# Two residual layer-normalised graph layers with listed sparse rows, dense fallback

A Trainium2 kernel in Tile, and a series of changes to it. Each change is traced through the code, then its result is given.

The kernel loads `adj` in 16 row blocks, marks which rows are nonzero in each 64-column window, and ranks them into four lists of up to 128 row numbers per window. The first six chunks of layer 0 use dense matmuls against `Y`; the other ten, and both hops of layer 1, gather listed rows with indirect DMAs from GpSimd and multiply them by compacted weights `rct` and `rc`. `next_job` keeps the previous chunk's gathered weights and starts the next chunk's gathers, with `rr_d` holding transposed and plain column blocks of `adj` side by side for chunks 6 to 15. Scratch views are carved out of `rc`, `rct` and `stage` before their final contents arrive, `Y` is reused after its contents are stored, and Tile orders reuse from the written order of accesses. If the lists miss any entry, `over` is set and a dense path under `tc.If(many == 1)` recomputes the output.

## The reference

~~~python
import numpy as np
import jax
import jax.numpy as jnp
def _softmax(x, axis=-1):
    return jax.nn.softmax(x, axis=axis)
def _gelu(x):
    return jax.nn.gelu(x, approximate=True)
def _silu(x):
    return jax.nn.silu(x)
def _sigmoid(x):
    return jax.nn.sigmoid(x)
def _layernorm(x, axis=-1, eps=1e-5):
    m = jnp.mean(x, axis=axis, keepdims=True)
    v = jnp.var(x, axis=axis, keepdims=True)
    return (x - m) / jnp.sqrt(v + eps)
def _scatter_add(tgt, idx, src, axis=0):
    return tgt.at[idx].add(src)
def _segment_sum(src, seg, n):
    return jax.ops.segment_sum(src, seg, n)
kernel_name = 'mk_adj_resnorm_d2_adj_128_c1771d'
def setup_inputs(seed: int = 0):
    np.random.seed(seed)
    _w = jnp.asarray
    def _rec_inputs():
        import jax
        import jax.numpy as jnp
        _gk = jax.random.key(seed)
        x = -0.0005207 + 1.001 * jax.random.normal(jax.random.fold_in(_gk, 1), (8, 2048, 128), jnp.float32)
        _a = jax.random.bernoulli(jax.random.fold_in(_gk, 2), 0.00195312, (2048, 2048))
        _a = jnp.logical_or(_a, jnp.swapaxes(_a, -1, -2))
        _a = jnp.logical_or(_a, jnp.eye(2048, dtype=bool))
        _af = _a.astype(jnp.float32)
        _af = _af * jax.random.uniform(jax.random.fold_in(_gk, 3), (2048, 2048), jnp.float32, 0.05, 5.22011)
        adj = _af
        return x, adj
    x, adj = _rec_inputs()
    def _L0_gnn_setup():
        import jax, jax.numpy as jnp
        import numpy as np
        B, N, D, OUT = (8, 2048, 128, 128)
        key = jax.random.key(seed)
        k1, k2, k3, k4, k5, k6 = jax.random.split(key, 6)
        stdv = 1.0 / np.sqrt(OUT)
        inputs = jax.random.normal(k1, (B, N, D), dtype=jnp.float32)
        relation = jax.random.normal(k2, (N, N), dtype=jnp.float32)
        gl = 1.0 / np.sqrt(2 * D + 1)
        g_w = jax.random.uniform(k3, (2 * D + 1,), minval=-gl, maxval=gl, dtype=jnp.float32)
        g_b = jax.random.uniform(k4, (), minval=-gl, maxval=gl, dtype=jnp.float32)
        weight = jax.random.uniform(k5, (D, OUT), minval=-stdv, maxval=stdv, dtype=jnp.float32)
        bias = jax.random.uniform(k6, (OUT,), minval=-stdv, maxval=stdv, dtype=jnp.float32)
        return {'inputs': inputs, 'relation': relation, 'g_w': g_w, 'g_b': g_b, 'weight': weight, 'bias': bias}
    _L0_gnn_all = _L0_gnn_setup()
    _L0_gnn_in = {k: v for k, v in _L0_gnn_all.items() if k in ('g_w', 'g_b', 'weight', 'bias', )}
    del _L0_gnn_all
    def _L1_gnn_setup():
        import jax, jax.numpy as jnp
        import numpy as np
        B, N, F_IN, F_OUT, ORDERS = (32, 2048, 128, 128, 2)
        NUM_MATRICES = 2 * ORDERS + 1
        def _cheb_hops(x0, A, orders):
            hops = []
            x1 = jnp.einsum('bnf,nw->bwf', x0, A)
            hops.append(x1)
            xk_1, xk_2 = (x1, x0)
            for _ in range(2, orders + 1):
                x2 = 2.0 * jnp.einsum('bnf,nw->bwf', xk_1, A) - xk_2
                hops.append(x2)
                xk_1, xk_2 = (x2, xk_1)
            return hops
        key = jax.random.key(seed)
        k1, k2, k3, k4, k5 = jax.random.split(key, 5)
        X = jax.random.normal(k1, (B, N, F_IN), dtype=jnp.float32)
        A1 = jax.random.uniform(k2, (N, N), dtype=jnp.float32) * (2.0 / N)
        A2 = jax.random.uniform(k3, (N, N), dtype=jnp.float32) * (2.0 / N)
        stdv = 1.0 / np.sqrt(F_OUT)
        Theta1 = jax.random.uniform(k4, (F_IN * NUM_MATRICES, F_OUT), dtype=jnp.float32, minval=-stdv, maxval=stdv)
        bias = jax.random.uniform(k5, (F_OUT,), dtype=jnp.float32, minval=-stdv, maxval=stdv)
        return {'X': X, 'A1': A1, 'A2': A2, 'Theta1': Theta1, 'bias': bias}
    _L1_gnn_all = _L1_gnn_setup()
    _L1_gnn_in = {k: v for k, v in _L1_gnn_all.items() if k in ('Theta1', 'bias', )}
    del _L1_gnn_all
    return {
        "x": x,
        "adj": adj,
        "L0_gnn_g_w": _L0_gnn_in["g_w"],
        "L0_gnn_g_b": _L0_gnn_in["g_b"],
        "L0_gnn_weight": _L0_gnn_in["weight"],
        "L0_gnn_bias": _L0_gnn_in["bias"],
        "L1_gnn_Theta1": _L1_gnn_in["Theta1"],
        "L1_gnn_bias": _L1_gnn_in["bias"],
    }
def reference(x, adj, L0_gnn_g_w, L0_gnn_g_b, L0_gnn_weight, L0_gnn_bias, L1_gnn_Theta1, L1_gnn_bias):
    import jax
    import jax.numpy as jnp
    def _L0_gnn_ref(inputs, relation, g_w, g_b, weight, bias):
        import jax, jax.numpy as jnp
        import numpy as np
        B, N, D, OUT = (8, 2048, 128, 128)
        b, n, d = inputs.shape
        w_j = g_w[:d]
        w_i = g_w[d:2 * d]
        w_r = g_w[2 * d]
        sj = inputs @ w_j
        si = inputs @ w_i
        res = si[:, :, None] + sj[:, None, :] + relation[None] * w_r + g_b
        agg = jnp.einsum('bij,bjd->bid', res, inputs)
        return agg @ weight + bias
    def _L1_gnn_ref(X, A1, A2, Theta1, bias):
        import jax, jax.numpy as jnp
        import numpy as np
        B, N, F_IN, F_OUT, ORDERS = (32, 2048, 128, 128, 2)
        NUM_MATRICES = 2 * ORDERS + 1
        def _cheb_hops(x0, A, orders):
            hops = []
            x1 = jnp.einsum('bnf,nw->bwf', x0, A)
            hops.append(x1)
            xk_1, xk_2 = (x1, x0)
            for _ in range(2, orders + 1):
                x2 = 2.0 * jnp.einsum('bnf,nw->bwf', xk_1, A) - xk_2
                hops.append(x2)
                xk_1, xk_2 = (x2, xk_1)
            return hops
        xs = [X] + _cheb_hops(X, A1, ORDERS) + _cheb_hops(X, A2, ORDERS)
        x = jnp.stack(xs, axis=2)
        b, n = (X.shape[0], X.shape[1])
        x = x.reshape(b, n, -1)
        out = jax.nn.relu(x @ Theta1 + bias)
        return out
    x = _layernorm(x + _L0_gnn_ref(x, adj, L0_gnn_g_w, L0_gnn_g_b, L0_gnn_weight, L0_gnn_bias), axis=-1)
    x = _layernorm(x + _L1_gnn_ref(x, adj, adj, L1_gnn_Theta1, L1_gnn_bias), axis=-1)
    return x
~~~

## The kernel

This version passes the check below.

~~~python
from contextlib import ExitStack
import concourse.bass as bass
import concourse.tile as tile
from concourse import mybir
from concourse.masks import make_identity
from concourse._compat import with_exitstack
F32 = mybir.dt.float32
I32 = mybir.dt.int32
AF = mybir.ActivationFunctionType
ALU = mybir.AluOpType
AX = mybir.AxisListType
EPS = 1e-5
@with_exitstack
def kernel_body(
    ctx: ExitStack,
    tc: tile.TileContext,
    x: bass.AP,
    adj: bass.AP,
    g_w: bass.AP,
    g_b: bass.AP,
    weight: bass.AP,
    bias0: bass.AP,
    theta: bass.AP,
    bias1: bass.AP,
    out: bass.AP,
):
    nc = tc.nc
    P = 128
    B, N, D = x.shape
    NC = N // P
    NG = NC // 4
    HB = B // 2
    BD = B * D
    TW = 64
    NW = N // TW
    KL = 4
    ND = 6
    PAD = 40000
    assert D == P and B == 8 and NW == 32
    y0_d = nc.dram_tensor("y0_d", (N, BD), F32).ap()
    rr_d = nc.dram_tensor("rr_d", (NC - ND, N, 2, P), F32).ap()
    u_d = nc.dram_tensor("u_d", (N, BD), F32).ap()
    y_d = nc.dram_tensor("y_d", (N, BD), F32).ap()
    xt_d = nc.dram_tensor("xt_d", (ND, P, BD), F32).ap()
    x1_d = nc.dram_tensor("x1_d", (N, BD), F32).ap()
    const = ctx.enter_context(tc.tile_pool(name="const", bufs=1))
    keep = ctx.enter_context(tc.tile_pool(name="keep", bufs=1))
    ypool = ctx.enter_context(tc.tile_pool(name="ypool", bufs=1))
    w4 = ctx.enter_context(tc.tile_pool(name="w4", bufs=5))
    w8 = ctx.enter_context(tc.tile_pool(name="w8", bufs=4))
    trp = ctx.enter_context(tc.tile_pool(name="trp", bufs=3))
    small = ctx.enter_context(tc.tile_pool(name="small", bufs=2))
    p_acc = ctx.enter_context(tc.tile_pool(name="p_acc", bufs=1, space=bass.MemoryType.PSUM))
    p_tr = ctx.enter_context(tc.tile_pool(name="p_tr", bufs=2, space=bass.MemoryType.PSUM))
    p_sm = ctx.enter_context(tc.tile_pool(name="p_sm", bufs=2, space=bass.MemoryType.PSUM))
    rc = keep.tile([P, NW, KL, TW], F32, name="rc")
    rct = keep.tile([P, NW - 2 * ND, KL, TW], F32, name="rct")
    idx = keep.tile([P, KL * NW], I32, name="idx")
    idr = keep.tile([P, KL * NW], I32, name="idr")
    idt = keep.tile([P, KL * NW], I32, name="idt")
    has = keep.tile([P, KL * NW], F32, name="has")
    over = keep.tile([1, 1], I32, name="over")
    Y = [ypool.tile([P, B, D], F32, name=f"Y{c}", tag=f"Y{c}") for c in range(NC)]
    stage = [keep.tile([P, 2 * KL * P], F32, name=f"stage{n}") for n in range(4)]
    bank = [p_acc.tile([P, HB, D], F32, name=f"acc{n}", tag=f"acc{n}") for n in range(4)]
    def rows4(name):
        return w4.tile([P, B, D], F32, name=name, tag="w4")
    def rows8(name, shape):
        return w8.tile(shape, F32, name=name, tag="w8")
    def flat(t):
        return t.rearrange("p b f -> p (b f)")
    ident = const.tile([P, P], F32)
    make_identity(nc, ident)
    w_sb = const.tile([P, D], F32)
    nc.scalar.dma_start(out=w_sb, in_=weight)
    wr = const.tile([P, 1], F32)
    nc.scalar.dma_start(out=wr, in_=g_w[2 * D:2 * D + 1][None, :].to_broadcast([P, 1]))
    gb = const.tile([P, 1], F32)
    nc.scalar.dma_start(out=gb, in_=g_b[None, :].to_broadcast([P, 1]))
    wx = const.tile([P, D + 2], F32)
    with nc.allow_non_contiguous_dma(reason="two columns of 128 numbers"):
        nc.scalar.dma_start(out=wx[:, D:D + 2], in_=g_w[0:2 * D].rearrange("(t p) -> p t", p=P))
    b0row = const.tile([1, D], F32)
    nc.scalar.dma_start(out=b0row, in_=bias0[None, :])
    b1bc = const.tile([P, 1, D], F32)
    nc.scalar.dma_start(out=b1bc[:, 0, :], in_=bias1[None, :].to_broadcast([P, D]))
    th = const.tile([P, 5, D], F32)
    nc.scalar.dma_start(out=th, in_=theta.rearrange("(m p) f -> p m f", p=P))
    nc.vector.tensor_scalar(wx[:, 0:D], w_sb, wr, None, op0=ALU.mult)
    nc.vector.tensor_add(th[:, 4, :], th[:, 2, :], th[:, 4, :])
    nc.vector.tensor_sub(th[:, 2, :], th[:, 0, :], th[:, 4, :])
    nc.vector.tensor_add(th[:, 0, :], th[:, 4, :], th[:, 4, :])
    nc.vector.tensor_add(th[:, 1, :], th[:, 1, :], th[:, 3, :])
    epst = const.tile([P, 1], F32)
    nc.vector.memset(epst, EPS)
    e8 = const.tile([1, B + 1], F32)
    nc.vector.memset(e8, 0.0)
    nc.vector.memset(e8[:, B:B + 1], 1.0)
    ones = const.tile([P, P], F32)
    nc.vector.memset(ones, 1.0)
    zero = const.tile([P, NW], F32)
    nc.vector.memset(zero, 0.0)
    sel = const.tile([P, 32], F32)
    nc.vector.tensor_add(sel, ident[:, 0:32], ident[:, 32:64])
    nc.vector.tensor_add(sel, sel, ident[:, 64:96])
    nc.vector.tensor_add(sel, sel, ident[:, 96:128])
    numi = const.tile([P, NC], I32)
    nc.gpsimd.iota(numi, pattern=[[P, NC]], base=1, channel_multiplier=1)
    num = const.tile([P, NC], F32)
    nc.vector.tensor_copy(num, numi)
    rc2 = rc.rearrange("p w k f -> p (w k f)")
    tmp = [rc2[:, NW * KL * TW - n * P:NW * KL * TW - (n - 1) * P] for n in range(1, 5)]
    coli = tmp[0].bitcast(I32).rearrange("p (k c t) -> p k c t", k=KL, c=NC)
    nc.gpsimd.iota(coli, pattern=[[0, KL], [1, NC], [0, 2]], base=0, channel_multiplier=0)
    col = tmp[1].rearrange("p (k c t) -> p k c t", k=KL, c=NC)
    nc.vector.tensor_copy(col, coli)
    lti = tmp[2].bitcast(I32)
    nc.gpsimd.iota(lti, pattern=[[1, P]], base=1, channel_multiplier=0)
    lt = tmp[3]
    nc.vector.tensor_copy(lt, lti)
    nc.vector.tensor_scalar(lt, lt, num[:, 0:1], None, op0=ALU.is_ge)
    si = const.tile([P, NC, B + 1], F32)
    nc.vector.memset(si, 1.0)
    flip = [0]
    def evict(dst, src, dve=None):
        flip[0] ^= 1
        if flip[0] if dve is None else dve:
            nc.vector.tensor_copy(dst, src)
        else:
            nc.scalar.copy(dst, src)
    def transpose4(srcs, name, t=None, dve=None):
        pt = p_tr.tile([P, 4, P], F32, name=f"pt_{name}", tag="pt")
        for i, s in enumerate(srcs):
            nc.tensor.transpose(pt[:, i, :], s, ident)
        if t is None:
            t = trp.tile([P, 4, P], F32, name=f"tr_{name}", tag="tr")
        evict(t, pt, dve)
        return t
    def batches_t(src, name, dve=None):
        return [
            transpose4([src[:, h * HB + i, :] for i in range(4)], f"{name}_{h}", dve=dve)
            for h in range(2)
        ]
    def layernorm(z, name):
        st = small.tile([P, 4, B], F32, name=f"st_{name}", tag="st")
        nc.vector.tensor_reduce(st[:, 0], z, AX.X, ALU.add)
        nc.vector.tensor_scalar(st[:, 1], st[:, 0], 1.0 / D, None, op0=ALU.mult)
        nc.vector.tensor_sub(z, z, st[:, 1][:, :, None].to_broadcast([P, B, D]))
        for h in range(2):
            hs = slice(h * HB, (h + 1) * HB)
            sq = small.tile([P, HB, D], F32, name=f"sq_{name}_{h}", tag="sq", bufs=1)
            nc.scalar.activation(sq, z[:, hs, :], AF.Square)
            nc.vector.tensor_reduce(st[:, 2, hs], sq, AX.X, ALU.add)
        nc.scalar.activation(st[:, 3], st[:, 2], AF.Sqrt, bias=epst, scale=1.0 / D)
        rs = small.tile([P, B], F32, name=f"rs_{name}", tag="rs")
        nc.vector.reciprocal(rs, st[:, 3])
        nc.vector.tensor_mul(z, z, rs[:, :, None].to_broadcast([P, B, D]))
    def load_x(c, name, q, t=None):
        if t is None:
            t = rows4(f"{name}{c}")
        tc.keep_in_program_order(
            q.dma_start(out=t, in_=x[:, c * P:(c + 1) * P, :].rearrange("b p f -> p b f"))
        )
        return t
    def load_rows(c, name, a=None):
        if a is None:
            a = rows8(f"{name}{c}", [P, N])
        tc.keep_in_program_order(nc.sync.dma_start(out=a, in_=adj[c * P:(c + 1) * P, :]))
        return a
    def transpose_rows(c, a, dve, at=None):
        if at is None:
            at = rows8(f"at{c}", [P, NC, P])
        for g in range(NG):
            transpose_group(c, a, at, g, dve)
        return at
    def transpose_group(c, a, at, g, dve=False):
        transpose4(
            [a[:, (4 * g + i) * P:(4 * g + i + 1) * P] for i in range(4)], f"a{c}_{g}",
            at[:, 4 * g:4 * g + 4, :], dve,
        )
    rct2 = rct.rearrange("p w k f -> p (w k f)")
    ams = [rc2[:, n * N:(n + 1) * N] for n in range(3)]
    ats = [rct2[:, n * N:(n + 1) * N].rearrange("p (c i) -> p c i", i=P) for n in range(2)]
    s1 = rct2[:, 2 * N:2 * N + NC * 64].rearrange("p (c h m) -> p c h m", h=2, m=32)
    nc.vector.memset(s1, 0.0)
    nc.vector.memset(s1[:, :, :, 0:1], 1.0)
    pcs = [p_sm.tile([P, HB, D], F32, name=f"pcs{h}", tag="sm") for h in range(2)]
    def column_sums(c0, xs):
        for h in range(2):
            for j in range(4):
                tc.keep_in_program_order(nc.tensor.matmul(
                    pcs[h][32 * j:32 * j + 32], s1[:, c0 + j, h, :],
                    xs[c0 + j][:, h * HB:(h + 1) * HB, :],
                    start=(c0 == 0), stop=(c0 == NC - 4), skip_group_check=True,
                    tile_position=(0, 32 * j),
                ))
    st3 = stage[2].rearrange("p (m c w) -> p m c w", m=2, c=NC)
    mk = st3[:, 0]
    mkt = st3[:, 1]
    nc.vector.memset(mkt[:, :, 0:2 * ND], 0.0)
    NA = 3
    first_at = {}
    stores = []
    def store_rt():
        for c, at in stores:
            tc.keep_in_program_order(nc.sync.dma_start(
                out=rr_d[c - ND, :, 0, :].rearrange("(j p) i -> p j i", p=P), in_=at
            ))
        stores.clear()
    def mask_rows(n, c):
        a = load_rows(c, "am", ams[n % 3])
        if len(stores) == 2:
            c1, at1 = stores.pop()
            store_rt()
            stores.append((c1, at1))
        nc.vector.tensor_reduce(
            mk[:, c, :], a.rearrange("p (w f) -> p w f", f=TW), AX.X, ALU.max,
            apply_absolute_value=True,
        )
        if c < NA:
            first_at[c] = transpose_rows(c, a, False)
        if c >= ND:
            at = transpose_rows(c, a, False, ats[c % 2])
            nc.vector.tensor_reduce(
                mkt[:, :, 2 * c:2 * c + 2], at.rearrange("p j (t f) -> p j t f", f=TW), AX.X,
                ALU.max, apply_absolute_value=True,
            )
            stores.append((c, at))
    xs = {}
    xslot = [rows4(f"xs{n}") for n in range(4)]
    for n in (0, 1, 3):
        xslot.append(stage[n].rearrange("p (b f) -> p b f", b=B))
    acc0 = bank[0:2]
    def y_chunk(c):
        xs[c] = load_x(c, "x", nc.sync, xslot[c % 9])
        xt = batches_t(xs[c], f"x{c}", False)
        for b in range(0, B, 2):
            py = bank[2 + b // 2 % 2].rearrange("p b f -> p (b f)").rearrange(
                "p (i f) -> p i f", i=2
            )
            for i in range(2):
                nc.tensor.matmul(
                    py[:, i, 0:D + 2], xt[b // HB][:, (b + i) % HB, :], wx,
                    start=True, stop=True,
                )
            nc.scalar.copy(Y[c][:, b:b + 2, :], py[:, :, 0:D])
            nc.vector.tensor_scalar(
                s1[:, c, b // HB, 1 + b % HB:3 + b % HB], py[:, :, D], gb, None, op0=ALU.add
            )
            nc.scalar.copy(si[:, c, b:b + 2], py[:, :, D + 1])
        for h in range(2):
            nc.tensor.matmul(
                acc0[h], first_at[0][:, c, :], Y[c][:, h * HB:(h + 1) * HB, :],
                start=(c == 0), stop=False, skip_group_check=True,
            )
        if c % 4 == 3:
            column_sums(c - 3, xs)
    order = list(range(NA)) + list(range(ND, NC)) + list(range(NA, ND))
    for n, c in enumerate(order):
        mask_rows(n, c)
        if n == NA:
            xw = rows8("xw", [P, 2, B, D])
            xslot += [xw[:, 0], xw[:, 1]]
        if n % 2 == 0:
            y_chunk(n // 2)
    store_rt()
    def si_t(c):
        pst = p_tr.tile([B + 1, P], F32, name=f"pst{c}", tag="pt")
        nc.tensor.transpose(pst, si[:, c, :], ident)
        sit = small.tile([B + 1, P], F32, name=f"sit{c}", tag="sit")
        nc.scalar.copy(sit, pst)
        return sit
    par = [0]
    def acc_pair():
        par[0] ^= 1
        return bank[2 * par[0]:2 * par[0] + 2]
    def rank1(c, accs, sit):
        for h in range(2):
            nc.tensor.matmul(
                accs[h], sit, ub[:, h * HB:(h + 1) * HB, :],
                start=False, stop=(c < ND), skip_group_check=True,
            )
    def finish0(c, accs, xr):
        for h in range(2):
            hs = slice(h * HB, (h + 1) * HB)
            nc.vector.tensor_add(xr[:, hs, :], accs[h], xr[:, hs, :])
        layernorm(xr, f"0_{c}")
        return xr
    def make_u(c, z, xt):
        for h in range(2):
            transpose4([z[:, h * HB + i, :] for i in range(4)], f"p{c}_{h}",
                       xt[:, h * HB:(h + 1) * HB, :])
        if c < ND:
            nc.scalar.dma_start(out=xt_d[c], in_=flat(xt))
        u = rows4(f"u{c}")
        for h in range(2):
            pp = p_sm.tile([P, HB, D], F32, name=f"pp{c}_{h}", tag="sm")
            for i in range(HB):
                nc.tensor.matmul(
                    pp[:, i, :], xt[:, h * HB + i, :], th[:, 0, :], start=True, stop=True
                )
            nc.scalar.copy(u[:, h * HB:(h + 1) * HB, :], pp)
        nc.scalar.dma_start(out=u_d[c * P:(c + 1) * P, :], in_=flat(u))
    mk2 = mk.rearrange("p c w -> p (c w)")
    nc.vector.tensor_max(mk, mk, mkt)
    nc.vector.tensor_scalar(mk, mk, 0.0, None, op0=ALU.is_gt)
    for t in range(2):
        nc.vector.memset(mk2[:, t::2 * NC + 2], 0.0)
    nc.vector.tensor_mul(mkt, mk, num[:, :, None].to_broadcast([P, NC, NW]))
    rank = p_tr.tile([P, NC, NW], F32, name="rank", tag="pt")
    nc.tensor.matmul(rank, lt, mk, start=True, stop=False, skip_group_check=True)
    for c in range(NC - 1):
        nc.tensor.matmul(
            rank[:, c + 1:, :], ones, mk[:, c, None, :].to_broadcast([P, NC - 1 - c, NW]),
            start=False, stop=(c == NC - 2), skip_group_check=True,
        )
    LW, LH = 11, 9
    first = [-1, 2, 6, 9]
    enc = rc2[:, 3 * N:3 * N + KL * LW * NW].rearrange("p (k c w) -> p k c w", k=KL, c=LW)
    for k in range(KL):
        lo, hi = max(first[k], 0), min(first[k] + LW, NC)
        e = enc[:, k, lo - first[k]:hi - first[k], :]
        nc.vector.scalar_tensor_tensor(
            e, rank[:, lo:hi, :], float(P * k), mkt[:, lo:hi, :], op0=ALU.is_gt, op1=ALU.mult
        )
        nc.vector.scalar_tensor_tensor(
            e, rank[:, lo:hi, :], float(P * (k + 1)), e, op0=ALU.is_le, op1=ALU.mult
        )
    cand = rc2[:, 0:LW * P].rearrange("p (c n) -> p c n", n=P)
    for g in range(0, LW, 4):
        ng = min(4, LW - g)
        pm = p_tr.tile([P, 4, P], F32, name=f"pm{g}", tag="pt")
        for i in range(ng):
            for k in range(KL):
                nc.tensor.matmul(
                    pm[NW * k:NW * k + NW, i, :],
                    enc[:, k, g + i, :] if 0 <= first[k] + g + i < NC else zero, ident,
                    start=True, stop=True, skip_group_check=True, tile_position=(0, NW * k),
                )
        evict(cand[:, g:g + ng, :], pm[:, 0:ng, :], g != 4)
    lists = rc2[:, N + 3 * P:N + 4 * P]
    def list_round(r):
        top = lists[:, 8 * r:8 * r + 8]
        part = cand[:, LW - LH:, :] if r < P // 16 else cand[:, :LH, :]
        part = part.rearrange("p c n -> p (c n)")
        nc.vector.max(top, part)
        nc.vector.match_replace(part, top, part, 0.0)
    for c in range(NC):
        if c >= NC // 2:
            y_chunk(c)
            for r in range(2):
                list_round(2 * (c - NC // 2) + r)
        tc.keep_in_program_order(
            nc.scalar.dma_start(out=y0_d[c * P:(c + 1) * P, :], in_=flat(Y[c]))
        )
    for c in range(ND, NC):
        tc.keep_in_program_order(
            nc.sync.dma_start(out=rr_d[c - ND, :, 1, :], in_=adj[:, c * P:(c + 1) * P])
        )
    lq = const.tile([P, B * (B + 1)], F32)
    nc.vector.memset(lq, 0.0)
    ub = const.tile([B + 1, B, D], F32)
    def make_ub():
        lq3 = lq.rearrange("p (b m) -> p b m", b=B)
        cs4 = rows4("cs4")
        for h in range(2):
            nc.scalar.copy(cs4[:, h * HB:(h + 1) * HB, :], pcs[h])
        pcq = p_tr.tile([P, B, 2], F32, name="pcq", tag="pt")
        for b in range(B):
            nc.tensor.matmul(
                pcq[:, b, :], cs4[:, b, :], sel[:, 0:2 + b % HB:1 + b % HB], start=True, stop=True
            )
        nc.vector.tensor_copy(lq[:, 0:(B - 1) * (B + 2) + 1:B + 2], pcq[:, :, 0])
        nc.vector.tensor_copy(lq3[:, :, B], pcq[:, :, 1])
        for h in range(2):
            pu = p_sm.tile([B + 1, HB, D], F32, name=f"pu{h}", tag="sm")
            for i in range(HB):
                nc.tensor.matmul(pu[:, i, :], lq3[:, h * HB + i, :], w_sb, start=True, stop=False)
                nc.tensor.matmul(pu[:, i, :], e8, b0row, start=False, stop=True)
            nc.vector.tensor_copy(ub[:, h * HB:(h + 1) * HB, :], pu)
    def lists_end():
        pl = p_tr.tile([P, KL * NW + 1], F32, name="pl", tag="pt")
        tc.keep_in_program_order(nc.tensor.transpose(pl[:, 0:P], lists, ident))
        nc.vector.tensor_scalar(has, pl[:, 0:P], 0.0, None, op0=ALU.is_gt)
        rown, colt, row2 = [rc2[:, N + n * P:N + (n + 1) * P] for n in range(3)]
        nc.vector.tensor_scalar(
            rown, pl[:, 0:P], 0.0, float(PAD + 1), op0=ALU.is_equal, op1=ALU.mult
        )
        nc.vector.scalar_tensor_tensor(rown, pl[:, 0:P], -1.0, rown, op0=ALU.add, op1=ALU.add)
        nc.vector.tensor_copy(idx, rown)
        col2 = col.rearrange("p k c t -> p (k c t)")
        nc.vector.tensor_scalar(row2, col2, float(ND), float(PAD), op0=ALU.is_lt, op1=ALU.mult)
        nc.vector.scalar_tensor_tensor(colt, col2, -float(ND), row2, op0=ALU.add, op1=ALU.add)
        nc.vector.scalar_tensor_tensor(row2, colt, float(N), rown, op0=ALU.mult, op1=ALU.add)
        nc.vector.tensor_copy(idt, row2)
        nc.vector.scalar_tensor_tensor(row2, rown, float(NC), col2, op0=ALU.mult, op1=ALU.add)
        nc.vector.tensor_copy(idr, row2)
        miss = const.tile([P, 2], F32)
        nc.vector.tensor_reduce(miss[:, 0:1], mk2, AX.X, ALU.add)
        nc.vector.tensor_reduce(miss[:, 1:2], has, AX.X, ALU.add)
        nc.vector.tensor_sub(miss[:, 0:1], miss[:, 0:1], miss[:, 1:2])
        nc.tensor.matmul(
            pl[0:1, P:P + 1], miss[:, 0:1], ones[:, 0:1], start=True, stop=True, skip_group_check=True
        )
        nc.vector.tensor_scalar(over, pl[0:1, P:P + 1], 0.5, None, op0=ALU.is_gt)
    def gather(out, src, ids, k, w, rows):
        nc.gpsimd.indirect_dma_start(
            out=out, out_offset=None, in_=src,
            in_offset=bass.IndirectOffsetOnAxis(ap=ids[:, k * NW + w:k * NW + w + 1], axis=0),
            bounds_check=rows - 1, oob_is_err=False,
        )
    adj128 = adj.rearrange("n (c f) -> (n c) f", f=P)
    rr128 = rr_d.rearrange("c n m f -> (c n) (m f)")
    turn = [0, 0]
    def gather_r(c):
        m = 2 if c >= ND else 1
        parts = []
        for t in range(2):
            w = 2 * c + t
            if t == 0 or m == 2:
                st = stage[turn[1] % len(stage)]
                turn[1] += 1
            st4 = st.rearrange("p (n k m f) -> p n k m f", n=3 - m, k=KL, m=m)[:, t * (2 - m)]
            for k in range(KL):
                gather(
                    st4[:, k].rearrange("p m f -> p (m f)"), rr128 if m == 2 else adj128,
                    idt if m == 2 else idr, k, w, N * (NC - ND) if m == 2 else N * NC,
                )
            parts.append((w, st4[:, :, :, TW * t:TW * t + TW], m))
        return parts
    def keep_r(w, st, m):
        hw = has[:, w::NW][:, :, None].to_broadcast([P, KL, TW])
        if m == 2:
            tc.keep_in_program_order(nc.vector.tensor_mul(rct[:, w - 2 * ND], st[:, :, 0, :], hw))
        tc.keep_in_program_order(nc.vector.tensor_mul(rc[:, w], st[:, :, m - 1, :], hw))
    jobs = list(range(ND, NC)) + list(range(ND))
    waiting = []
    def next_job():
        for j in waiting:
            keep_r(*j)
        waiting[:] = gather_r(jobs.pop(0)) if jobs else []
    pending, accs, xr = None, acc0, load_x(0, "xr", nc.sync)
    at1, ar2 = first_at[1], None
    for c in range(ND):
        if c + 1 < ND:
            if NA <= c + 2 < ND:
                ar2 = load_rows(c + 2, "ar")
            xr1 = load_x(c + 1, "xr", nc.sync)
        if c > 0:
            next_job()
            z = finish0(c, accs, xr)
        if c + 1 < ND:
            accs, sit = acc_pair(), si_t(c + 1)
            at2 = first_at.get(c + 2)
            for j in range(NC):
                if j == 8 and c == 0:
                    lists_end()
                    make_ub()
                    rank1(0, acc0, si_t(0))
                    z = finish0(0, acc0, xr)
                if j == 8:
                    next_job()
                if ar2 is not None and j % 2 == 0 and j >= 8:
                    if j == 8:
                        at2 = rows8(f"at{c + 2}", [P, NC, P])
                    transpose_group(c + 2, ar2, at2, j // 2 - 4)
                for h in range(2):
                    nc.tensor.matmul(
                        accs[h], at1[:, j, :], Y[j][:, h * HB:(h + 1) * HB, :],
                        start=(j == 0), stop=False, skip_group_check=True,
                    )
            rank1(c + 1, accs, sit)
            at1, ar2 = at2, None
        next_job()
        if pending is not None:
            make_u(*pending)
        pending, xr = (c, z, rows4(f"xt{c}")), xr1
    def fetch(src, name, out=None):
        t = rows4(name) if out is None else out
        tc.keep_in_program_order(nc.sync.dma_start(out=flat(t), in_=src))
        return t
    NG4 = 12
    G = [flat(y) for y in Y[:NG4]]
    spare = Y[NG4:]
    for n in range(4):
        pair = rows8(f"x1p{n}", [P, 2, B, D])
        spare += [pair[:, 0], pair[:, 1]]
    for n in range((NW - 2 * ND) * KL * TW // BD):
        spare.append(rct2[:, n * BD:(n + 1) * BD].rearrange("p (b f) -> p b f", b=B))
    x1t = dict(zip(list(range(ND, NC)) + list(range(ND)), spare))
    own = {}
    def fetch_own(i, src, c):
        t = fetch(src[c * P:(c + 1) * P, :], f"own{i}_{c}")
        r = small.tile([P, P], F32, name=f"rd{i}_{c}", tag="rd", bufs=3)
        tc.keep_in_program_order(nc.sync.dma_start(
            out=r, in_=rr_d[c - ND, c * P:(c + 1) * P, 0, :] if i == 0
            else adj[c * P:(c + 1) * P, c * P:(c + 1) * P],
        ))
        own[i, c] = t, r
    def own_rows(i, c, accs, start):
        t, r = own.pop((i, c))
        for h in range(2):
            nc.tensor.matmul(
                accs[h], r, t[:, h * HB:(h + 1) * HB, :], start=start, stop=False,
                skip_group_check=True,
            )
    def listed_rows(i, src, c, accs, ks):
        for k in ks:
            rows = min(first[k] + LW, NC) * P
            gs = []
            for t in range(2):
                g = G[turn[0] % NG4]
                turn[0] += 1
                gather(g, src[0:rows, :], idx, k, 2 * c + t, rows)
                gs.append(g)
            for h in range(2):
                for t in range(2):
                    w = 2 * c + t
                    nc.tensor.matmul(
                        accs[h][TW * t:TW * t + TW],
                        rc[:, w, k, :] if i else rct[:, w - 2 * ND, k, :],
                        gs[t][:, h * HB * D:(h + 1) * HB * D],
                        start=False, stop=(k == KL - 1), skip_group_check=True,
                        tile_position=(0, TW * t),
                    )
    with nc.allow_non_contiguous_dma(reason="512-byte rows of a diagonal block"):
        for c in range(ND, NC):
            fetch_own(0, y0_d, c)
            xr = load_x(c, "xs", nc.sync)
            sit = si_t(c)
            if c > ND and c % 2 == 1 or not jobs:
                next_job()
            accs = acc_pair()
            own_rows(0, c, accs, True)
            rank1(c, accs, sit)
            listed_rows(0, y0_d, c, accs, range(KL))
            make_u(*pending)
            z = finish0(c, accs, xr)
            pending = (c, z, x1t[c])
        assert not jobs and not waiting
        for c in range(ND):
            if c < 2:
                fetch_own(1, u_d, c)
            fetch(xt_d[c], f"xt_{c}", x1t[c])
        make_u(*pending)
        def hop(i, src):
            def begin(c):
                if (i, c) not in own:
                    fetch_own(i, src, c)
                accs = acc_pair()
                for h in range(2):
                    for b in range(HB):
                        nc.tensor.matmul(
                            accs[h][:, b, :], x1t[c][:, h * HB + b, :], th[:, i, :],
                            start=(b == 0), stop=False, skip_group_check=True,
                        )
                own_rows(i, c, accs, False)
                return accs
            def end(c, accs):
                z = rows4(f"z{i}_{c}")
                for h in range(2):
                    hs = slice(h * HB, (h + 1) * HB)
                    if i == 1:
                        evict(z[:, hs, :], accs[h], h == 1)
                        continue
                    pt = p_tr.tile([P, HB, P], F32, name=f"pt_r{c}_{h}", tag="pt")
                    for b in range(HB):
                        nc.tensor.transpose(pt[:, b, :], x1t[c][:, h * HB + b, :], ident)
                    nc.vector.tensor_add(z[:, hs, :], accs[h], b1bc.to_broadcast([P, HB, D]))
                    nc.vector.scalar_tensor_tensor(
                        z[:, hs, :], z[:, hs, :], 0.0, pt, op0=ALU.max, op1=ALU.add
                    )
                if i == 1:
                    nc.scalar.dma_start(out=y_d[c * P:(c + 1) * P, :], in_=flat(z))
                else:
                    layernorm(z, f"1_{c}")
                    nc.scalar.dma_start(
                        out=out[:, c * P:(c + 1) * P, :].rearrange("b p f -> p b f"), in_=z
                    )
            early = [begin(0)]
            listed_rows(i, src, 0, early[0], (0, 1))
            early.append(begin(1))
            listed_rows(i, src, 1, early[1], (0, 1))
            for c in range(NC):
                if c < 2:
                    accs = early[c]
                    listed_rows(i, src, c, accs, (2, 3))
                else:
                    accs = begin(c)
                    listed_rows(i, src, c, accs, range(KL))
                end(c, accs)
        hop(1, u_d)
        hop(2, y_d)
    def blocks(name, src, c, tr):
        accs = acc_pair()
        for n in range(NC):
            rows = fetch(src[n * P:(n + 1) * P, :], f"{name}{c}_{n}")
            r = small.tile([P, P], F32, name=f"r{name}{c}_{n}", tag="rd", bufs=3)
            i, j = (c, n) if tr else (n, c)
            nc.sync.dma_start(out=r, in_=adj[i * P:(i + 1) * P, j * P:(j + 1) * P])
            if tr:
                pr = p_tr.tile([P, P], F32, name=f"pr{c}_{n}", tag="pt")
                nc.tensor.transpose(pr, r, ident)
                nc.vector.tensor_copy(r, pr)
            for h in range(2):
                nc.tensor.matmul(
                    accs[h], r, rows[:, h * HB:(h + 1) * HB, :],
                    start=(n == 0), stop=False, skip_group_check=True,
                )
        return accs
    many = nc.values_load(over, min_val=0, max_val=1)
    with tc.If(many == 1), nc.allow_non_contiguous_dma(reason="512-byte rows of a block"):
        for c in range(NC):
            xr = load_x(c, "xd", nc.sync)
            accs = blocks("d0", y0_d, c, True)
            rank1(c, accs, si_t(c))
            z = finish0(c, accs, xr)
            nc.scalar.dma_start(out=x1_d[c * P:(c + 1) * P, :], in_=flat(z))
            make_u(c, z, rows4(f"xtd{c}"))
        for i, src in ((1, u_d), (2, y_d)):
            for c in range(NC):
                x1 = fetch(x1_d[c * P:(c + 1) * P, :], f"x1_{i}_{c}")
                xt = batches_t(x1, f"q{i}_{c}", True)
                accs = blocks(f"d{i}", src, c, False)
                for h in range(2):
                    for b in range(HB):
                        nc.tensor.matmul(
                            accs[h][:, b, :], xt[h][:, b, :], th[:, i, :],
                            start=False, stop=(b == HB - 1), skip_group_check=True,
                        )
                z = rows4(f"zd{i}_{c}")
                for h in range(2):
                    hs = slice(h * HB, (h + 1) * HB)
                    if i == 1:
                        nc.scalar.copy(z[:, hs, :], accs[h])
                        continue
                    nc.vector.tensor_add(z[:, hs, :], accs[h], b1bc.to_broadcast([P, HB, D]))
                    nc.vector.scalar_tensor_tensor(
                        z[:, hs, :], z[:, hs, :], 0.0, x1[:, hs, :], op0=ALU.max, op1=ALU.add
                    )
                if i == 1:
                    nc.scalar.dma_start(out=y_d[c * P:(c + 1) * P, :], in_=flat(z))
                else:
                    layernorm(z, f"d_{c}")
                    nc.scalar.dma_start(
                        out=out[:, c * P:(c + 1) * P, :].rearrange("b p f -> p b f"), in_=z
                    )
_INS = [
    "x", "adj", "L0_gnn_g_w", "L0_gnn_g_b", "L0_gnn_weight", "L0_gnn_bias",
    "L1_gnn_Theta1", "L1_gnn_bias",
]
_OUTS = [((8, 2048, 128), "float32")]
def kernel(**inputs):
    import numpy as _np
    import concourse.bacc as _bacc
    import concourse.tile as _tile
    from concourse import mybir as _mybir
    from concourse.bass_utils import run_bass_kernel_spmd as _run
    nc = _bacc.Bacc("TRN2", target_bir_lowering=False, num_devices=1)
    arrays, args = {}, []
    for name in _INS:
        a = _np.atleast_1d(_np.ascontiguousarray(inputs[name]))
        arrays[f"in_{name}_dram"] = a
        args.append(nc.dram_tensor(f"in_{name}_dram", a.shape, _mybir.dt.from_np(a.dtype), kind="ExternalInput").ap())
    for i, (shape, dtype) in enumerate(_OUTS):
        dt = _mybir.dt.from_np(_np.dtype(dtype))
        args.append(nc.dram_tensor(f"out_{i}_dram", shape, dt, kind="ExternalOutput").ap())
    with _tile.TileContext(nc) as tc:
        kernel_body(tc, *args)
    r = _run(nc, [arrays], core_ids=[0])
    got = tuple(r.results[0][f"out_{i}_dram"] for i in range(len(_OUTS)))
    return got[0]
~~~

## The check

Each version is built for the chip and then run in the instruction-level simulator with its race detector on. The run must end, and the outputs must be finite and agree with the reference within bounds. A version can fail by a data race (a PSUM bank conflict among them), a semaphore race, a deadlock, NaN or inf, wrong values, a read of memory that it has not written, or a refusal by the build. The simulator fills memory that was never written with NaN and refuses most reads of bytes that still belong to an earlier tile. Tile gives a tile its slot at its first write; tiles of one tag take their slots in the order in which the code first writes them, while other ready work may be reordered; a deadlock over slots is found when the kernel is built.

## Change 1, to the kernel above

~~~diff
--- before.py
+++ after.py
@@ -38,7 +38,9 @@
     PAD = 40000
     assert D == P and B == 8 and NW == 32
     y0_d = nc.dram_tensor("y0_d", (N, BD), F32).ap()
-    rr_d = nc.dram_tensor("rr_d", (NC - ND, N, 2, P), F32).ap()
+    rr_d = [
+        nc.dram_tensor(f"rr_d{c}", (N, 2, P), F32).ap() for c in range(ND, NC)
+    ]
     u_d = nc.dram_tensor("u_d", (N, BD), F32).ap()
     y_d = nc.dram_tensor("y_d", (N, BD), F32).ap()
     xt_d = nc.dram_tensor("xt_d", (ND, P, BD), F32).ap()
@@ -57,7 +59,6 @@
     rct = keep.tile([P, NW - 2 * ND, KL, TW], F32, name="rct")
     idx = keep.tile([P, KL * NW], I32, name="idx")
     idr = keep.tile([P, KL * NW], I32, name="idr")
-    idt = keep.tile([P, KL * NW], I32, name="idt")
     has = keep.tile([P, KL * NW], F32, name="has")
     over = keep.tile([1, 1], I32, name="over")
     Y = [ypool.tile([P, B, D], F32, name=f"Y{c}", tag=f"Y{c}") for c in range(NC)]
@@ -204,7 +205,7 @@
     def store_rt():
         for c, at in stores:
             tc.keep_in_program_order(nc.sync.dma_start(
-                out=rr_d[c - ND, :, 0, :].rearrange("(j p) i -> p j i", p=P), in_=at
+                out=rr_d[c - ND][:, 0, :].rearrange("(j p) i -> p j i", p=P), in_=at
             ))
         stores.clear()
     def mask_rows(n, c):
@@ -353,10 +354,12 @@
         tc.keep_in_program_order(
             nc.scalar.dma_start(out=y0_d[c * P:(c + 1) * P, :], in_=flat(Y[c]))
         )
-    for c in range(ND, NC):
-        tc.keep_in_program_order(
-            nc.sync.dma_start(out=rr_d[c - ND, :, 1, :], in_=adj[:, c * P:(c + 1) * P])
-        )
+    def copy_r(c0, c1):
+        for c in range(c0, c1):
+            tc.keep_in_program_order(
+                nc.sync.dma_start(out=rr_d[c - ND][:, 1, :], in_=adj[:, c * P:(c + 1) * P])
+            )
+    copy_r(ND, ND + 2)
     lq = const.tile([P, B * (B + 1)], F32)
     nc.vector.memset(lq, 0.0)
     ub = const.tile([B + 1, B, D], F32)
@@ -389,10 +392,6 @@
         nc.vector.scalar_tensor_tensor(rown, pl[:, 0:P], -1.0, rown, op0=ALU.add, op1=ALU.add)
         nc.vector.tensor_copy(idx, rown)
         col2 = col.rearrange("p k c t -> p (k c t)")
-        nc.vector.tensor_scalar(row2, col2, float(ND), float(PAD), op0=ALU.is_lt, op1=ALU.mult)
-        nc.vector.scalar_tensor_tensor(colt, col2, -float(ND), row2, op0=ALU.add, op1=ALU.add)
-        nc.vector.scalar_tensor_tensor(row2, colt, float(N), rown, op0=ALU.mult, op1=ALU.add)
-        nc.vector.tensor_copy(idt, row2)
         nc.vector.scalar_tensor_tensor(row2, rown, float(NC), col2, op0=ALU.mult, op1=ALU.add)
         nc.vector.tensor_copy(idr, row2)
         miss = const.tile([P, 2], F32)
@@ -410,7 +409,6 @@
             bounds_check=rows - 1, oob_is_err=False,
         )
     adj128 = adj.rearrange("n (c f) -> (n c) f", f=P)
-    rr128 = rr_d.rearrange("c n m f -> (c n) (m f)")
     turn = [0, 0]
     def gather_r(c):
         m = 2 if c >= ND else 1
@@ -423,8 +421,9 @@
             st4 = st.rearrange("p (n k m f) -> p n k m f", n=3 - m, k=KL, m=m)[:, t * (2 - m)]
             for k in range(KL):
                 gather(
-                    st4[:, k].rearrange("p m f -> p (m f)"), rr128 if m == 2 else adj128,
-                    idt if m == 2 else idr, k, w, N * (NC - ND) if m == 2 else N * NC,
+                    st4[:, k].rearrange("p m f -> p (m f)"),
+                    rr_d[c - ND].rearrange("n m f -> n (m f)") if m == 2 else adj128,
+                    idx if m == 2 else idr, k, w, N if m == 2 else N * NC,
                 )
             parts.append((w, st4[:, :, :, TW * t:TW * t + TW], m))
         return parts
@@ -446,6 +445,8 @@
             if NA <= c + 2 < ND:
                 ar2 = load_rows(c + 2, "ar")
             xr1 = load_x(c + 1, "xr", nc.sync)
+        if c < 2:
+            copy_r(ND + 2 + 4 * c, ND + 6 + 4 * c)
         if c > 0:
             next_job()
             z = finish0(c, accs, xr)
@@ -493,7 +494,7 @@
         t = fetch(src[c * P:(c + 1) * P, :], f"own{i}_{c}")
         r = small.tile([P, P], F32, name=f"rd{i}_{c}", tag="rd", bufs=3)
         tc.keep_in_program_order(nc.sync.dma_start(
-            out=r, in_=rr_d[c - ND, c * P:(c + 1) * P, 0, :] if i == 0
+            out=r, in_=rr_d[c - ND][c * P:(c + 1) * P, 0, :] if i == 0
             else adj[c * P:(c + 1) * P, c * P:(c + 1) * P],
         ))
         own[i, c] = t, r
~~~

The change splits `rr_d` into one DRAM tensor per chunk, gathers from each with `idx` instead of `idt`, and issues the `adj` column copies in stages. Two things are to be checked: whether `idx` with bound `N` selects the intended rows and skips empty entries, and whether `copy_r` fills each chunk's tensor before `gather_r` reads it.

`num` counts rows from 1, so a list entry is a row number plus one, or 0 when empty. `rown` turns these into the row, or into -1 + 40001 = 40000, and `idx` is its integer copy. Each tensor viewed as `n m f -> n (m f)` has 2048 rows of 256 floats, and `bounds_check` is 2047. Rows 0 to 2047 pass and 40000 is skipped. Choosing `rr_d[c - ND]` replaces the offset that `idt` carried, and no line reads `idt` any more. Skipped entries keep older finite `stage` numbers, which `keep_r` multiplies by a zero of `has`.

`store_rt` writes half 0 of all ten tensors, the last of them in the call right after the mask loop. Half 1 is written by `copy_r` for chunks 6 and 7 before the first-layer loop, 8 to 11 at the top of `c` = 0, and 12 to 15 at the top of `c` = 1. `next_job` gathers 6 and 7 during `c` = 0, 8 to 10 during `c` = 1, 11 to 13 during `c` = 2, then 14 and 15. Every copy precedes its gather in the code, and Tile turns that write and read of one tensor into a wait.

Verdict: it passes the check.

Result: the version passed the check.

## Change 2, on top of change 1

~~~diff
--- before.py
+++ after.py
@@ -142,9 +142,11 @@
             transpose4([src[:, h * HB + i, :] for i in range(4)], f"{name}_{h}", dve=dve)
             for h in range(2)
         ]
-    def layernorm(z, name):
+    def layernorm(z, name, pin=False):
         st = small.tile([P, 4, B], F32, name=f"st_{name}", tag="st")
-        nc.vector.tensor_reduce(st[:, 0], z, AX.X, ALU.add)
+        head = nc.vector.tensor_reduce(st[:, 0], z, AX.X, ALU.add)
+        if pin:
+            tc.keep_in_program_order(head)
         nc.vector.tensor_scalar(st[:, 1], st[:, 0], 1.0 / D, None, op0=ALU.mult)
         nc.vector.tensor_sub(z, z, st[:, 1][:, :, None].to_broadcast([P, B, D]))
         for h in range(2):
@@ -259,11 +261,10 @@
     order = list(range(NA)) + list(range(ND, NC)) + list(range(NA, ND))
     for n, c in enumerate(order):
         mask_rows(n, c)
-        if n == NA:
+        if n == NA - 1:
             xw = rows8("xw", [P, 2, B, D])
             xslot += [xw[:, 0], xw[:, 1]]
-        if n % 2 == 0:
-            y_chunk(n // 2)
+        y_chunk(n)
     store_rt()
     def si_t(c):
         pst = p_tr.tile([B + 1, P], F32, name=f"pst{c}", tag="pt")
@@ -281,11 +282,12 @@
                 accs[h], sit, ub[:, h * HB:(h + 1) * HB, :],
                 start=False, stop=(c < ND), skip_group_check=True,
             )
-    def finish0(c, accs, xr):
+    def finish0(c, accs, xr, norm=True):
         for h in range(2):
             hs = slice(h * HB, (h + 1) * HB)
             nc.vector.tensor_add(xr[:, hs, :], accs[h], xr[:, hs, :])
-        layernorm(xr, f"0_{c}")
+        if norm:
+            layernorm(xr, f"0_{c}")
         return xr
     def make_u(c, z, xt):
         for h in range(2):
@@ -302,6 +304,12 @@
                 )
             nc.scalar.copy(u[:, h * HB:(h + 1) * HB, :], pp)
         nc.scalar.dma_start(out=u_d[c * P:(c + 1) * P, :], in_=flat(u))
+    def copy_r(c0, c1):
+        for c in range(c0, c1):
+            tc.keep_in_program_order(
+                nc.sync.dma_start(out=rr_d[c - ND][:, 1, :], in_=adj[:, c * P:(c + 1) * P])
+            )
+    copy_r(ND, ND + 2)
     mk2 = mk.rearrange("p c w -> p (c w)")
     nc.vector.tensor_max(mk, mk, mkt)
     nc.vector.tensor_scalar(mk, mk, 0.0, None, op0=ALU.is_gt)
@@ -328,17 +336,18 @@
             e, rank[:, lo:hi, :], float(P * (k + 1)), e, op0=ALU.is_le, op1=ALU.mult
         )
     cand = rc2[:, 0:LW * P].rearrange("p (c n) -> p c n", n=P)
-    for g in range(0, LW, 4):
-        ng = min(4, LW - g)
-        pm = p_tr.tile([P, 4, P], F32, name=f"pm{g}", tag="pt")
-        for i in range(ng):
-            for k in range(KL):
-                nc.tensor.matmul(
-                    pm[NW * k:NW * k + NW, i, :],
-                    enc[:, k, g + i, :] if 0 <= first[k] + g + i < NC else zero, ident,
-                    start=True, stop=True, skip_group_check=True, tile_position=(0, NW * k),
-                )
-        evict(cand[:, g:g + ng, :], pm[:, 0:ng, :], g != 4)
+    def candidates():
+        for g in range(0, LW, 4):
+            ng = min(4, LW - g)
+            pm = p_tr.tile([P, 4, P], F32, name=f"pm{g}", tag="pt")
+            for i in range(ng):
+                for k in range(KL):
+                    tc.keep_in_program_order(nc.tensor.matmul(
+                        pm[NW * k:NW * k + NW, i, :],
+                        enc[:, k, g + i, :] if 0 <= first[k] + g + i < NC else zero, ident,
+                        start=True, stop=True, skip_group_check=True, tile_position=(0, NW * k),
+                    ))
+            evict(cand[:, g:g + ng, :], pm[:, 0:ng, :], g != 4)
     lists = rc2[:, N + 3 * P:N + 4 * P]
     def list_round(r):
         top = lists[:, 8 * r:8 * r + 8]
@@ -346,20 +355,6 @@
         part = part.rearrange("p c n -> p (c n)")
         nc.vector.max(top, part)
         nc.vector.match_replace(part, top, part, 0.0)
-    for c in range(NC):
-        if c >= NC // 2:
-            y_chunk(c)
-            for r in range(2):
-                list_round(2 * (c - NC // 2) + r)
-        tc.keep_in_program_order(
-            nc.scalar.dma_start(out=y0_d[c * P:(c + 1) * P, :], in_=flat(Y[c]))
-        )
-    def copy_r(c0, c1):
-        for c in range(c0, c1):
-            tc.keep_in_program_order(
-                nc.sync.dma_start(out=rr_d[c - ND][:, 1, :], in_=adj[:, c * P:(c + 1) * P])
-            )
-    copy_r(ND, ND + 2)
     lq = const.tile([P, B * (B + 1)], F32)
     nc.vector.memset(lq, 0.0)
     ub = const.tile([B + 1, B, D], F32)
@@ -385,7 +380,7 @@
         pl = p_tr.tile([P, KL * NW + 1], F32, name="pl", tag="pt")
         tc.keep_in_program_order(nc.tensor.transpose(pl[:, 0:P], lists, ident))
         nc.vector.tensor_scalar(has, pl[:, 0:P], 0.0, None, op0=ALU.is_gt)
-        rown, colt, row2 = [rc2[:, N + n * P:N + (n + 1) * P] for n in range(3)]
+        rown, row2 = [rc2[:, N + n * P:N + (n + 1) * P] for n in range(2)]
         nc.vector.tensor_scalar(
             rown, pl[:, 0:P], 0.0, float(PAD + 1), op0=ALU.is_equal, op1=ALU.mult
         )
@@ -447,19 +442,32 @@
             xr1 = load_x(c + 1, "xr", nc.sync)
         if c < 2:
             copy_r(ND + 2 + 4 * c, ND + 6 + 4 * c)
-        if c > 0:
+        if 1 <= c <= 2:
+            for n in range(8 * c - 8, 8 * c):
+                tc.keep_in_program_order(
+                    nc.sync.dma_start(out=y0_d[n * P:(n + 1) * P, :], in_=flat(Y[n]))
+                )
+        if c == 0:
+            make_ub()
+            rank1(0, accs, si_t(0))
+        if c >= 2:
             next_job()
-            z = finish0(c, accs, xr)
+        z = finish0(c, accs, xr, c != 1)
         if c + 1 < ND:
             accs, sit = acc_pair(), si_t(c + 1)
             at2 = first_at.get(c + 2)
             for j in range(NC):
-                if j == 8 and c == 0:
+                if c == 0 and j == 4:
+                    candidates()
+                    for r in range(10):
+                        list_round(r)
+                if c == 1 and j == 0:
+                    for r in range(10, P // 8):
+                        list_round(r)
+                if c == 1 and j == 12:
                     lists_end()
-                    make_ub()
-                    rank1(0, acc0, si_t(0))
-                    z = finish0(0, acc0, xr)
-                if j == 8:
+                    layernorm(z, "0_1", True)
+                if c >= 2 and j == 8:
                     next_job()
                 if ar2 is not None and j % 2 == 0 and j >= 8:
                     if j == 8:
@@ -472,7 +480,8 @@
                     )
             rank1(c + 1, accs, sit)
             at1, ar2 = at2, None
-        next_job()
+        if c >= 1:
+            next_job()
         if pending is not None:
             make_u(*pending)
         pending, xr = (c, z, rows4(f"xt{c}")), xr1
~~~

The change runs every `y_chunk` inside the mask loop and moves the candidate lists and the `y0_d` stores into the first-layer loop, where `lists_end` now runs at `c` = 1 instead of `c` = 0. Two things are to be checked: whether `enc`, `cand`, `lists` and `col` stay intact in `rc2` until their last reads, and whether all `y0_d` rows are stored before they are gathered and before `G` reuses `Y`.

In `rc2`, `cand` takes columns 0 to 1408, `lists` 2432 to 2560, `enc` 6144 to 7552 and `col` 7936 to 8064. The loads into `ams` stop at 6144 and end with the mask loop, before `candidates()` writes `cand`. Ten `list_round` calls at `c` = 0 and six at `c` = 1 make the 16 rounds of 8 columns that fill `lists`. `lists_end` then writes only 2048 to 2304 of `rc2`. `keep_r` is the next writer of `rc`. The first `next_job` ends `c` = 1 with `waiting` empty, so `keep_r` starts at `c` = 2, after `lists_end` at `j` = 12 of `c` = 1. All four views are finished by then.

All 16 `y_chunk` calls now stand in the mask loop, so every `Y[n]` is written there. The `y0_d` stores cover 0 to 7 at `c` = 1 and 8 to 15 at `c` = 2. The first reads of `y0_d`, `fetch_own(0, y0_d, c)` and `listed_rows`, come in the following loop, as do the gathers into `G`. Tile therefore makes the reads wait for the stores, and makes the overwriting of `Y` wait for the stores' reads.

Verdict: it passes the check.

Result: the version passed the check.

## Change 3, to the kernel above

~~~diff
--- before.py
+++ after.py
@@ -471,7 +471,8 @@
                     )
             rank1(c + 1, accs, sit)
             at1, ar2 = at2, None
-        next_job()
+        if c >= 1:
+            next_job()
         if pending is not None:
             make_u(*pending)
         pending, xr = (c, z, rows4(f"xt{c}")), xr1
@@ -493,7 +494,7 @@
         t = fetch(src[c * P:(c + 1) * P, :], f"own{i}_{c}")
         r = small.tile([P, P], F32, name=f"rd{i}_{c}", tag="rd", bufs=3)
         tc.keep_in_program_order(nc.sync.dma_start(
-            out=r, in_=rr_d[c - ND, c * P:(c + 1) * P, 0, :] if i == 0
+            out=r, in_=rr_d[c - ND][c * P:(c + 1) * P, 0, :] if i == 0
             else adj[c * P:(c + 1) * P, c * P:(c + 1) * P],
         ))
         own[i, c] = t, r
~~~

The change skips the `next_job` call at the end of the first iteration over `ND` chunks and indexes `rr_d` in two steps in `fetch_own`. Two things are to be checked: whether the remaining `next_job` calls empty `jobs` and `waiting` before `rct` and `rc` are needed, and whether `rr_d[c - ND][c * P:(c + 1) * P, 0, :]` names the same block as before.

`jobs` holds 16 chunks: 6 to 15, then 0 to 5. With the end call skipped at `c` = 0, `next_job` runs once there and gathers 6. `c` = 1 gathers 7 to 9, `c` = 2 gathers 10 to 12, `c` = 3 gathers 13 to 15, `c` = 4 gathers 0 to 2, and `c` = 5, with two calls, gathers 3 and 4. Chunk 15 is kept by the call that gathers 0, so `rct` is complete before the loop over `range(ND, NC)` reads it.

That loop starts with `jobs` equal to `[5]`. At `c` = 6 the condition is false. At `c` = 7 it keeps 4 and gathers 5, and at `c` = 8 `not jobs` holds and 5 is kept. The assertion passes, and `rc` is complete before `hop(1, u_d)`.

`rr_d` is an access pattern of shape (10, 2048, 2, 128). `rr_d[c - ND]` drops the first dimension at offset `(c - ND)` × 524288. The remaining index adds `c * P` × 256 and leaves 128 rows of 128 floats at step 256. The four-part index gives the same offset, shape and steps.

Verdict: it passes the check.

Result: the version passed the check.

## Change 4, to the kernel above

~~~diff
--- before.py
+++ after.py
@@ -353,10 +353,12 @@
         tc.keep_in_program_order(
             nc.scalar.dma_start(out=y0_d[c * P:(c + 1) * P, :], in_=flat(Y[c]))
         )
-    for c in range(ND, NC):
-        tc.keep_in_program_order(
-            nc.sync.dma_start(out=rr_d[c - ND, :, 1, :], in_=adj[:, c * P:(c + 1) * P])
-        )
+    def copy_r(c0, c1):
+        for c in range(c0, c1):
+            tc.keep_in_program_order(
+                nc.sync.dma_start(out=rr_d[c - ND][:, 1, :], in_=adj[:, c * P:(c + 1) * P])
+            )
+    copy_r(ND, ND + 2)
     lq = const.tile([P, B * (B + 1)], F32)
     nc.vector.memset(lq, 0.0)
     ub = const.tile([B + 1, B, D], F32)
~~~

The change wraps the copies of `adj` columns into `rr_d` in a function `copy_r`, indexes `rr_d` in two steps, and calls the function for `ND` to `ND + 2`. Two things are to be checked: whether `rr_d[c - ND][:, 1, :]` addresses the same region as the single index, and whether every `rr_d` row that `gather_r` reads has both halves written.

`rr_d` has shape (10, 2048, 2, 128), so a chunk spans 524288 floats and a row spans 256. `rr_d[c - ND][:, 1, :]` starts at `(c - ND)` × 524288 + 128 and takes 128 floats from each of 2048 rows at step 256. The single index names the same region.

`store_rt` writes half 0 of chunks 6 to 15. Half 1 comes from `copy_r`, whose call `copy_r(ND, ND + 2)` runs its loop for `c` = 6 and 7 alone. The loop it replaces ran to `NC`, so half 1 of chunks 8 to 15 now has no writer.

At `c` = 0 of the first-layer loop, two `next_job` calls gather chunks 6 and 7, whose rows are whole. At the top of `c` = 1 the third calls `gather_r(8)`. Its `idt` entries select rows from 2 × 2048 on in `rr128`, and each 256-float row carries 128 floats that were never written, which the simulator holds as NaN. `has` is 1 for listed rows, so `keep_r` would put those numbers into `rc`. On a chip the `adj` weights would be lost as well.

Verdict: it produces NaN or inf.

Result: the version produced NaN or inf.

~~~text
NonfiniteError: rr_d has 16384 nan elements, 50% of the runs that the gather moves
~~~

## Change 5, on top of change 2

~~~diff
--- before.py
+++ after.py
@@ -440,34 +440,19 @@
             if NA <= c + 2 < ND:
                 ar2 = load_rows(c + 2, "ar")
             xr1 = load_x(c + 1, "xr", nc.sync)
-        if c < 2:
-            copy_r(ND + 2 + 4 * c, ND + 6 + 4 * c)
-        if 1 <= c <= 2:
-            for n in range(8 * c - 8, 8 * c):
-                tc.keep_in_program_order(
-                    nc.sync.dma_start(out=y0_d[n * P:(n + 1) * P, :], in_=flat(Y[n]))
-                )
-        if c == 0:
-            make_ub()
-            rank1(0, accs, si_t(0))
-        if c >= 2:
+        if c > 0:
             next_job()
-        z = finish0(c, accs, xr, c != 1)
+            z = finish0(c, accs, xr)
         if c + 1 < ND:
             accs, sit = acc_pair(), si_t(c + 1)
             at2 = first_at.get(c + 2)
             for j in range(NC):
-                if c == 0 and j == 4:
-                    candidates()
-                    for r in range(10):
-                        list_round(r)
-                if c == 1 and j == 0:
-                    for r in range(10, P // 8):
-                        list_round(r)
-                if c == 1 and j == 12:
+                if j == 8 and c == 0:
                     lists_end()
-                    layernorm(z, "0_1", True)
-                if c >= 2 and j == 8:
+                    make_ub()
+                    rank1(0, acc0, si_t(0))
+                    z = finish0(0, acc0, xr)
+                if j == 8:
                     next_job()
                 if ar2 is not None and j % 2 == 0 and j >= 8:
                     if j == 8:
~~~

The change restores an earlier form of the first-layer loop, with `lists_end`, `make_ub` and the first `finish0` at `j == 8`, and removes the loop's calls to `candidates`, `list_round`, `copy_r` and the `y0_d` stores. Two things are to be checked: whether `lists` is filled before `lists_end` transposes it, and whether `y0_d` and `rr_d` are fully written before they are read.

`lists` is `rc2[:, N + 3 * P:N + 4 * P]`, which lies inside `ams[1]`. The removed calls to `candidates()` and `list_round` were what filled `cand` and `lists`. The last load into `ams[1]` is at `n` = 13, where `order` gives chunk 3, so `lists_end` transposes `adj[384:512, 384:512]`. Its zeros become index 40000. Its diagonal is nonzero, and a value v of 1 to 5.22 becomes v - 1, a row between 0 and 4. `idx` is therefore written, but with matrix values in place of row numbers.

Of the column copies only `copy_r(ND, ND + 2)` remains, which completes `rr_d6` and `rr_d7`. `next_job` gathers chunk 6 at `c` = 0, chunk 7 at the top of `c` = 1 and chunk 8 at `j` = 8 of `c` = 1. That job reads eight columns of `idx`, each with one diagonal entry. Its in-range entries pull rows of `rr_d8` whose second 128 floats were never written, and the simulator holds NaN there.

`y0_d` has lost all 16 stores too, but `fetch_own(0, y0_d, c)` first reads it in the next loop, so `rr_d8` is met first.

Verdict: it produces NaN or inf.

Result: the version produced NaN or inf.

~~~text
NonfiniteError: rr_d8 has 128 nan elements, 50% of the runs that the gather moves
~~~
